# A change to a kernel

A Trainium2 kernel in Tile for eight cores. Each change is traced through the code before it is run; then its result is given, and at the end why.

## The inputs

From the reference program:

~~~python
kernel_name = 'mk_macaron_d1_jaxref_r8_0dc3fc'
~~~

The reference program's inputs, by name, type and shape, before any split over the cores:

~~~text
L0_attn_hidden_states: bfloat16 [16, 256, 128]
L0_attn_Wq: bfloat16 [128, 128]
L0_attn_Wk: bfloat16 [128, 128]
L0_attn_Wv: bfloat16 [128, 128]
L0_attn_Wo: bfloat16 [128, 128]
L0_ffn_gate_w: bfloat16 [8, 128]
L0_ffn_expert_bias: bfloat16 [8]
L0_ffn_w1: bfloat16 [8, 128, 352]
L0_ffn_w2: bfloat16 [8, 352, 128]
L0_ffn_w3: bfloat16 [8, 128, 352]
~~~

## The kernel

This version passes the check below.

~~~python
import numpy as np
import ml_dtypes
import concourse.tile as tile
import concourse.bass as bass
from concourse import mybir
from concourse.masks import make_identity
BF = mybir.dt.bfloat16
F32 = mybir.dt.float32
ACTF = mybir.ActivationFunctionType
ALU = mybir.AluOpType
AX = mybir.AxisListType
NE, D, HID = 8, 128, 352
KC = (128, 128, 96)
EPS = 1e-5
def input_shard_spec():
    return {"L0_attn_hidden_states": (("core_a", "core_b", "hbm"), None, None)}
def hid_cols(w, k):
    return w[:, k:256:2] if k < 2 else w[:, 256:352]
def kernel(tc, ins, outs):
    nc = tc.nc
    x_d = ins["L0_attn_hidden_states"]
    out = outs[0]
    V, S, G, T = nc.vector, nc.scalar, nc.gpsimd, nc.tensor
    mask_np = np.zeros((128, 4), np.float32)
    for p in range(128):
        mask_np[p, (p % 32) // 8] = 1.0
    mask_d = nc.inline_tensor(mask_np, name="headmask")
    with tc.sbuf_pool(name="const", bufs=1) as cp, tc.sbuf_pool(name="work", bufs=1) as wp, \
            tc.psum_pool(name="misc", bufs=1) as mp:
        xb = cp.tile([128, 4, D], BF, name="xb")
        nc.sync.dma_start(out=xb[:].rearrange("p (b c) d -> p b c d", b=2),
                          in_=x_d.rearrange("b (p c) d -> p b c d", c=2))
        gate = cp.tile([8, D], BF, name="gate")
        nc.scalar.dma_start(out=gate[:], in_=ins["L0_ffn_gate_w"][:, :])
        bias = cp.tile([128, NE], BF, name="bias")
        nc.scalar.dma_start(out=bias[:], in_=ins["L0_ffn_expert_bias"].rearrange("(o e) -> o e", o=1).to_broadcast([128, NE]))
        w1 = cp.tile([128, NE, HID], BF, name="w1")
        w3 = cp.tile([128, NE, HID], BF, name="w3")
        w2 = cp.tile([128, NE, 3, D], BF, name="w2")
        for lo, hi in ((0, 1), (1, 2), (2, 4), (4, 6), (6, 8)):
            for t, nm in ((w1, "L0_ffn_w1"), (w3, "L0_ffn_w3")):
                nc.sync.dma_start(out=t[:, lo:hi, :], in_=ins[nm][lo:hi, :, :].rearrange("e d h -> d e h"))
            nc.sync.dma_start(out=w2[:, lo:hi, 0:2, :],
                              in_=ins["L0_ffn_w2"][lo:hi, 0:256, :].rearrange("e (p k) d -> p e k d", k=2))
            nc.sync.dma_start(out=w2[0:96, lo:hi, 2, :],
                              in_=ins["L0_ffn_w2"][lo:hi, 256:352, :].rearrange("e p d -> p e d"))
        wqkvo = cp.tile([128, 4, D], BF, name="wqkvo")
        for i, nm in enumerate(("Wq", "Wk", "Wv", "Wo")):
            nc.sync.dma_start(out=wqkvo[:, i, :], in_=ins["L0_attn_" + nm][:, :])
        hmask = cp.tile([128, 4], F32, name="hmask")
        nc.scalar.dma_start(out=hmask[:], in_=mask_d[:, :])
        ident = cp.tile([128, 128], BF, name="ident")
        make_identity(nc, ident[:])
        vaug = cp.tile([128, 4, 16, 9], BF, name="vaug")
        G.memset(vaug[:, :, :, 8:9], 1.0)
        epst = cp.tile([128, 1], F32, name="epst")
        G.memset(epst[:], EPS)
        gT = cp.tile([128, NE], BF, name="gT")
        ps = mp.tile([128, 512], BF, name="ps", tag="m")
        T.transpose(ps[:, 0:8], gate[:], ident[0:8, 0:8])
        V.tensor_copy(gT[:], ps[:, 0:8])
        wT = cp.tile([128, 4, D], BF, name="wT")
        def ln_stats(x, tag):
            st = wp.tile([128, 4, 6], F32, name="st", tag=tag + "st")
            mv = wp.tile([128, 4, 2], F32, name="mv", tag=tag + "mv")
            for c in range(4):
                V.bn_stats(st[:, c, :], x[:, c, :])
                V.bn_aggr(mv[:, c, :], st[:, c, :])
            rstd = wp.tile([128, 4], F32, name="rstd", tag=tag + "rstd")
            S.activation(rstd[:], mv[:, :, 1], ACTF.Ln, bias=epst[:])
            S.activation(rstd[:], rstd[:], ACTF.Exp, scale=-0.5)
            return mv, rstd
        def ffn(x, tag):
            mv, rstd = ln_stats(x, tag)
            hi = wp.tile([128, 4, D], BF, name="hi", tag="hi")
            lo = wp.tile([128, 4, D], BF, name="lo", tag="lo")
            for c in range(4):
                V.tensor_scalar(hi[:, c, :], x[:, c, :], mv[:, c, 0:1], None, op0=ALU.subtract)
                V.scalar_tensor_tensor(lo[:, c, :], x[:, c, :], mv[:, c, 0:1], hi[:, c, :],
                                       op0=ALU.subtract, op1=ALU.subtract)
            hiT = wp.tile([128, 512], BF, name="hiT", tag="hiT")
            loT = wp.tile([128, 512], BF, name="loT", tag="loT")
            for src, dst in ((hi, hiT), (lo, loT)):
                pt = fp.tile([128, 512], BF, name="pt", tag="s")
                for c in range(4):
                    T.transpose(pt[:, c * 128:(c + 1) * 128], src[:, c, :], ident[:])
                S.copy(dst[:], pt[:])
            lg = fp.tile([128, 4, NE], F32, name="lg", tag="s")
            for c in range(4):
                T.matmul(lg[:, c, :], lhsT=hiT[:, c * 128:(c + 1) * 128], rhs=gT[:], start=True, stop=False)
                T.matmul(lg[:, c, :], lhsT=loT[:, c * 128:(c + 1) * 128], rhs=gT[:], start=False, stop=True)
            rb = rstd[:].unsqueeze(2).to_broadcast([128, 4, NE])
            z = wp.tile([128, 4, NE], F32, name="z", tag="z")
            V.tensor_tensor(z[:], lg[:], rb, op=ALU.mult)
            m = wp.tile([128, 4], F32, name="m", tag="m")
            V.tensor_reduce(m[:], z[:], axis=AX.X, op=ALU.max)
            V.tensor_tensor(z[:], z[:], m[:].unsqueeze(2).to_broadcast([128, 4, NE]), op=ALU.subtract)
            S.activation(z[:], z[:], ACTF.Exp)
            sm = wp.tile([128, 4], F32, name="sm", tag="sm")
            V.tensor_reduce(sm[:], z[:], axis=AX.X, op=ALU.add)
            V.reciprocal(sm[:], sm[:])
            V.tensor_tensor(z[:], z[:], sm[:].unsqueeze(2).to_broadcast([128, 4, NE]), op=ALU.mult)
            sel = wp.tile([128, 4, NE], F32, name="sel", tag="sel")
            V.tensor_tensor(sel[:], z[:], bias[:].unsqueeze(1).to_broadcast([128, 4, NE]), op=ALU.add)
            top = wp.tile([128, 4, 8], F32, name="top", tag="top")
            for c in range(4):
                V.max(top[:, c, :], sel[:, c, :])
            V.tensor_tensor(sel[:], sel[:], top[:, :, 1:2].to_broadcast([128, 4, NE]), op=ALU.is_ge)
            V.tensor_tensor(z[:], z[:], rb, op=ALU.mult)
            wgt = wp.tile([128, 4, NE], BF, name="wgt", tag="wgt")
            V.tensor_tensor(wgt[:], z[:], sel[:], op=ALU.mult)
            y = fp.tile([128, 4, D], F32, name="y", tag="y", bufs=1)
            for e in range(NE):
                sb = fp.tile([128, 512], F32, name="sb", tag="s")
                for c in range(4):
                    T.matmul(sb[:, c * 128:(c + 1) * 128],
                             lhsT=wgt[:, c, e:e + 1].to_broadcast([128, 128]), rhs=ident[:],
                             start=True, stop=True)
                xs = wp.tile([128, 512], BF, name="xs", tag="xs", bufs=3)
                V.tensor_tensor(xs[:], hiT[:], sb[:], op=ALU.mult)
                hs = []
                for k in range(3):
                    a = fp.tile([128, 512], F32, name="a", tag="ab", bufs=4)
                    b = fp.tile([128, 512], F32, name="b", tag="ab", bufs=4)
                    M = KC[k]
                    T.matmul(a[0:M, :], lhsT=hid_cols(w1[:, e, :], k), rhs=xs[:], start=True, stop=True)
                    T.matmul(b[0:M, :], lhsT=hid_cols(w3[:, e, :], k), rhs=xs[:], start=True, stop=True)
                    sl = wp.tile([128, 512], BF, name="sl", tag="sl", bufs=4)
                    S.activation(sl[0:M, :], a[0:M, :], ACTF.Silu)
                    h = wp.tile([128, 512], BF, name="h", tag="h", bufs=6)
                    V.tensor_tensor(h[0:M, :], sl[0:M, :], b[0:M, :], op=ALU.mult)
                    hs.append(h)
                for k in range(3):
                    M = KC[k]
                    for c in range(4):
                        T.matmul(y[:, c, :], lhsT=hs[k][0:M, c * 128:(c + 1) * 128], rhs=w2[0:M, e, k, :],
                                 start=(e == 0 and k == 0 and c == 0), stop=(e == NE - 1 and k == 2),
                                 skip_group_check=True)
            return y
        x1 = wp.tile([128, 4, D], F32, name="x1")
        with tc.psum_pool(name="ffn1", bufs=2, reuse_waits="tile") as fp:
            y = ffn(xb, "f1")
            for c in range(4):
                V.scalar_tensor_tensor(x1[:, c, :], y[:, c, :], 0.5, xb[:, c, :], op0=ALU.mult, op1=ALU.add)
        ps = mp.tile([128, 512], BF, name="ps", tag="m")
        for i in range(4):
            T.transpose(ps[:, i * 128:(i + 1) * 128], wqkvo[:, i, :], ident[:])
        V.tensor_copy(wT[:], ps[:])
        x2 = wp.tile([128, 4, D], F32, name="x2")
        with tc.psum_pool(name="attn", bufs=3, reuse_waits="tile") as ap_:
            mv, rstd = ln_stats(x1, "at")
            xh = wp.tile([128, 4, D], BF, name="xh")
            xhT = wp.tile([128, 512], BF, name="xhT")
            pt = ap_.tile([128, 512], BF, name="pt", tag="o", bufs=1)
            for c in range(4):
                V.tensor_scalar(xh[:, c, :], x1[:, c, :], mv[:, c, 0:1], rstd[:, c:c + 1],
                                op0=ALU.subtract, op1=ALU.mult)
                T.transpose(pt[:, c * 128:(c + 1) * 128], xh[:, c, :], ident[:])
            S.copy(xhT[:], pt[:])
            kT = wp.tile([128, 512], BF, name="kT")
            qm = wp.tile([128, 4, 512], BF, name="qm")
            pk = ap_.tile([128, 1024], F32, name="pk", tag="S")
            T.matmul(pk[:, 0:512], lhsT=wT[:, 1, :], rhs=xhT[:], start=True, stop=True)
            T.matmul(pk[:, 512:1024], lhsT=wT[:, 0, :], rhs=xhT[:], start=True, stop=True)
            S.copy(kT[:], pk[:, 0:512])
            for j in range(4):
                V.tensor_scalar(qm[:, j, :], pk[:, 512:1024], hmask[:, j:j + 1], None, op0=ALU.mult)
            pv = ap_.tile([128, 4, D], F32, name="pv", tag="S")
            for c in range(4):
                T.matmul(pv[:, c, :], lhsT=xhT[:, c * 128:(c + 1) * 128], rhs=wT[:, 2, :], start=True, stop=True)
            S.copy(vaug[:, :, :, 0:8], pv[:].rearrange("p c (h d) -> p c h d", d=8))
            for b in range(2):
                o = ap_.tile([128, 2, 16, 9], F32, name="o", tag="o", bufs=1)
                first = True
                for jp in range(2):
                    for gp in range(2):
                        pts = []
                        for tci in range(2):
                            sp = ap_.tile([128, 2, 512], F32, name="sp", tag="S")
                            for gi in range(2):
                                g = gp * 2 + gi
                                r = slice(32 * g, 32 * g + 32)
                                T.matmul(sp[:, gi, :], lhsT=kT[r, b * 256 + tci * 128: b * 256 + tci * 128 + 128],
                                         rhs=qm[r, 2 * jp:2 * jp + 2, b * 256:(b + 1) * 256], start=True, stop=True)
                            pe = wp.tile([128, 2, 2, 256], BF, name="pe", tag="pe", bufs=6)
                            S.activation(pe[:].rearrange("p a b c -> p a (b c)"), sp[:], ACTF.Exp, scale=float(1 / np.sqrt(8)))
                            pts.append(pe)
                        for gi in range(2):
                            for jj in range(2):
                                h = 4 * (gp * 2 + gi) + 2 * jp + jj
                                for sc in range(2):
                                    for tci in range(2):
                                        T.matmul(o[:, sc, h, :], lhsT=pts[tci][:, gi, jj, sc * 128:(sc + 1) * 128],
                                                 rhs=vaug[:, 2 * b + tci, h, :], start=first, stop=tci == 1,
                                                 skip_group_check=True)
                                        first = False
                rl = wp.tile([128, 2, 16, 1], F32, name="rl", tag="rl", bufs=2)
                V.reciprocal(rl[:], o[:, :, :, 8:9])
                ao = wp.tile([128, 2, 16, 8], BF, name="ao", tag="ao", bufs=2)
                V.tensor_tensor(ao[:].rearrange("p a h d -> p (a h) d"), o[:].rearrange("p a h d -> p (a h) d")[:, :, 0:8],
                                rl[:].rearrange("p a h d -> p (a h) d").to_broadcast([128, 32, 8]), op=ALU.mult)
                pt = mp.tile([128, 256], BF, name="pt2", tag="m")
                for sc in range(2):
                    T.transpose(pt[:, sc * 128:(sc + 1) * 128], ao[:, sc, :, :].rearrange("p h d -> p (h d)"), ident[:])
                aoT = wp.tile([128, 256], BF, name="aoT", tag="aoT", bufs=2)
                V.tensor_copy(aoT[:], pt[:])
                py = mp.tile([128, 2, D], F32, name="py", tag="m")
                for sc in range(2):
                    T.matmul(py[:, sc, :], lhsT=aoT[:, sc * 128:(sc + 1) * 128], rhs=wT[:, 3, :], start=True, stop=True)
                V.tensor_tensor(x2[:, 2 * b:2 * b + 2, :], py[:], x1[:, 2 * b:2 * b + 2, :], op=ALU.add)
        mine = wp.tile([128, 4, D], BF, name="mine")
        with tc.psum_pool(name="ffn2", bufs=2, reuse_waits="tile") as fp:
            y = ffn(x2, "f2")
            V.scalar_tensor_tensor(mine[:], y[:], 0.5, x2[:], op0=ALU.mult, op1=ALU.add)
        every = wp.tile([128, 8, 512], BF, name="every")
        with tc.collective(replica_groups=[list(range(8))], shared_outs=[every[:]], sems=1) as cc:
            (recv,) = cc.sems
            cc.remote_dma_broadcast_einops(every[:], mine[:].rearrange("p c d -> p (c d)"), remote_sem=recv, repeat="R p f -> S p R f")
            cc.wait_inc(recv, 16, acquire=[every[:]])
        ov = out.rearrange("(r b) (p c) d -> r p b c d", b=2, c=2)
        ev = every[:].rearrange("p r (b c d) -> p r b c d", b=2, c=2)
        for r in range(8):
            nc.sync.dma_start(out=ov[r], in_=ev[:, r])
~~~

## The check

Each version is built for the chip and then run in the instruction-level simulator with its race detector on. The run must end, and the outputs must be finite and agree with the reference within bounds. A version can fail by a data race, a semaphore race, a deadlock, NaN or inf, wrong values, a read of memory that it has not written, or a refusal by the build. The simulator fills memory that was never written with NaN and refuses most reads of bytes that still belong to an earlier tile. Tile gives a tile its slot at its first write; tiles of one tag take their slots in the order in which the code first writes them, while other ready work may be reordered; a deadlock over slots is found when the kernel is built.

## Change 1, to the kernel above

~~~diff
--- before.py
+++ after.py
@@ -1,223 +1,423 @@
 import numpy as np
-import ml_dtypes
 import concourse.tile as tile
 import concourse.bass as bass
 from concourse import mybir
 from concourse.masks import make_identity
 BF = mybir.dt.bfloat16
 F32 = mybir.dt.float32
+I32 = mybir.dt.int32
 ACTF = mybir.ActivationFunctionType
 ALU = mybir.AluOpType
 AX = mybir.AxisListType
+ET = mybir.EngineType
 NE, D, HID = 8, 128, 352
 KC = (128, 128, 96)
 EPS = 1e-5
+LNEXP = "natural_log_exp_and_others"
 def input_shard_spec():
     return {"L0_attn_hidden_states": (("core_a", "core_b", "hbm"), None, None)}
-def hid_cols(w, k):
-    return w[:, k:256:2] if k < 2 else w[:, 256:352]
+def constants():
+    t = np.zeros((128, 30), np.float32)
+    for p in range(128):
+        t[p, (p % 32) // 8] = 1.0
+        t[p, 4:12] = np.arange(8) - 100
+        t[p, 12:20] = 8.0 ** np.arange(8)
+        t[p, 20] = p if p < 8 else 0
+        for e in range(8):
+            t[p, 21 + e] = 1.0 if p < e else (-100.0 if p == e else 0.0)
+        t[p, 29] = 1.0
+    return t
+def drive(main, side, every=1):
+    for _ in main:
+        for _ in range(every):
+            next(side, None)
+    for _ in side:
+        pass
 def kernel(tc, ins, outs):
     nc = tc.nc
     x_d = ins["L0_attn_hidden_states"]
     out = outs[0]
     V, S, G, T = nc.vector, nc.scalar, nc.gpsimd, nc.tensor
-    mask_np = np.zeros((128, 4), np.float32)
-    for p in range(128):
-        mask_np[p, (p % 32) // 8] = 1.0
-    mask_d = nc.inline_tensor(mask_np, name="headmask")
+    tab_d = nc.inline_tensor(constants(), name="ctab")
     with tc.sbuf_pool(name="const", bufs=1) as cp, tc.sbuf_pool(name="work", bufs=1) as wp, \
-            tc.psum_pool(name="misc", bufs=1) as mp:
+            tc.psum_pool(name="ps", bufs=1, reuse_waits="tile") as pp_, \
+            tc.manual_schedule(engines={ET.PE, ET.DVE, ET.Activation}):
+        nbufs = {"S": 3, "a": 2, "m": 1, "o": 1, "y": 1}
+        turn = [0]
+        def bank(shape, dt, tags):
+            turn[0] += 1
+            tag = tags[turn[0] % len(tags)]
+            return pp_.tile(shape, dt, name="ps_" + tag, tag=tag, bufs=nbufs[tag])
+        S.preload_act_table_set(LNEXP)
         xb = cp.tile([128, 4, D], BF, name="xb")
         nc.sync.dma_start(out=xb[:].rearrange("p (b c) d -> p b c d", b=2),
                           in_=x_d.rearrange("b (p c) d -> p b c d", c=2))
         gate = cp.tile([8, D], BF, name="gate")
         nc.scalar.dma_start(out=gate[:], in_=ins["L0_ffn_gate_w"][:, :])
+        tab = cp.tile([128, 30], F32, name="tab")
+        nc.scalar.dma_start(out=tab[:], in_=tab_d[:, :])
         bias = cp.tile([128, NE], BF, name="bias")
         nc.scalar.dma_start(out=bias[:], in_=ins["L0_ffn_expert_bias"].rearrange("(o e) -> o e", o=1).to_broadcast([128, NE]))
         w1 = cp.tile([128, NE, HID], BF, name="w1")
         w3 = cp.tile([128, NE, HID], BF, name="w3")
         w2 = cp.tile([128, NE, 3, D], BF, name="w2")
-        for lo, hi in ((0, 1), (1, 2), (2, 4), (4, 6), (6, 8)):
+        for lo, hi_ in ((0, 4), (4, 8)):
             for t, nm in ((w1, "L0_ffn_w1"), (w3, "L0_ffn_w3")):
-                nc.sync.dma_start(out=t[:, lo:hi, :], in_=ins[nm][lo:hi, :, :].rearrange("e d h -> d e h"))
-            nc.sync.dma_start(out=w2[:, lo:hi, 0:2, :],
-                              in_=ins["L0_ffn_w2"][lo:hi, 0:256, :].rearrange("e (p k) d -> p e k d", k=2))
-            nc.sync.dma_start(out=w2[0:96, lo:hi, 2, :],
-                              in_=ins["L0_ffn_w2"][lo:hi, 256:352, :].rearrange("e p d -> p e d"))
+                nc.sync.dma_start(out=t[:, lo:hi_, :], in_=ins[nm][lo:hi_, :, :].rearrange("e d h -> d e h"))
+            nc.sync.dma_start(out=w2[:, lo:hi_, 0:2, :],
+                              in_=ins["L0_ffn_w2"][lo:hi_, 0:256, :].rearrange("e (p k) d -> p e k d", k=2))
+            nc.sync.dma_start(out=w2[0:96, lo:hi_, 2, :],
+                              in_=ins["L0_ffn_w2"][lo:hi_, 256:352, :].rearrange("e p d -> p e d"))
         wqkvo = cp.tile([128, 4, D], BF, name="wqkvo")
         for i, nm in enumerate(("Wq", "Wk", "Wv", "Wo")):
             nc.sync.dma_start(out=wqkvo[:, i, :], in_=ins["L0_attn_" + nm][:, :])
-        hmask = cp.tile([128, 4], F32, name="hmask")
-        nc.scalar.dma_start(out=hmask[:], in_=mask_d[:, :])
         ident = cp.tile([128, 128], BF, name="ident")
         make_identity(nc, ident[:])
-        vaug = cp.tile([128, 4, 16, 9], BF, name="vaug")
-        G.memset(vaug[:, :, :, 8:9], 1.0)
         epst = cp.tile([128, 1], F32, name="epst")
         G.memset(epst[:], EPS)
-        gT = cp.tile([128, NE], BF, name="gT")
-        ps = mp.tile([128, 512], BF, name="ps", tag="m")
-        T.transpose(ps[:, 0:8], gate[:], ident[0:8, 0:8])
-        V.tensor_copy(gT[:], ps[:, 0:8])
+        cb = cp.tile([128, 30], BF, name="cb")
+        G.tensor_copy(cb[:], tab[:])
+        hmask = tab[:, 0:4]
+        iota = tab[:, 4:12]
+        pow8 = tab[:, 12:20]
+        ecol = cb[:, 20:21]
+        tri = cb[:, 21:29]
+        ones = cb[:, 29:30]
+        Pm, us, w8, sT = [], [], [], []
+        for b in range(2):
+            for lst, n, nm in ((Pm, 8, "Pm"), (us, 1, "us"), (w8, 1, "w8"), (sT, 256, "sT")):
+                t = cp.tile([128, n], BF, name="%s%d" % (nm, b))
+                G.memset(t[:], 0.0)
+                lst.append(t)
+        vaug = [cp.tile([128, 2, 16, 9], BF, name="vaug%d" % b) for b in range(2)]
+        for b in range(2):
+            G.memset(vaug[b][:, :, :, 8:9], 1.0)
+        gT = cp.tile([128, 2, NE], BF, name="gT")
         wT = cp.tile([128, 4, D], BF, name="wT")
-        def ln_stats(x, tag):
-            st = wp.tile([128, 4, 6], F32, name="st", tag=tag + "st")
-            mv = wp.tile([128, 4, 2], F32, name="mv", tag=tag + "mv")
-            for c in range(4):
+        hiT = [wp.tile([128, 256], BF, name="hiT%d" % b) for b in range(2)]
+        xs2 = [wp.tile([128, 256], BF, name="xs%d" % i) for i in range(2)]
+        hb = [wp.tile([128, 256], BF, name="hb%d" % k) for k in range(3)]
+        x1 = [wp.tile([128, 2, D], F32, name="x1_%d" % b) for b in range(2)]
+        x2 = [wp.tile([128, 2, D], F32, name="x2_%d" % b) for b in range(2)]
+        kT = [wp.tile([128, 256], BF, name="kT%d" % b) for b in range(2)]
+        qm = [wp.tile([128, 4, 256], BF, name="qm%d" % b) for b in range(2)]
+        mine = [wp.tile([128, 2, D], BF, name="mine%d" % b) for b in range(2)]
+        ofin = [None, None]
+        def copy(eng):
+            return S.copy if eng is S else eng.tensor_copy
+        def rsqrt(var, n, tag):
+            v = wp.tile([128, n], F32, name="nv", tag=tag + "nv")
+            y = wp.tile([128, n], F32, name="ny", tag=tag + "ny")
+            t = wp.tile([128, n], F32, name="nt", tag=tag + "nt")
+            G.tensor_scalar(v[:], var, EPS, None, op0=ALU.add)
+            G.tensor_scalar(y[:].bitcast(I32), v[:].bitcast(I32), -0.5, 1597463007.0, op0=ALU.mult, op1=ALU.add)
+            for _ in range(3):
+                G.tensor_tensor(t[:], y[:], y[:], op=ALU.mult)
+                G.tensor_tensor(t[:], t[:], v[:], op=ALU.mult)
+                G.tensor_scalar(t[:], t[:], -0.5, 1.5, op0=ALU.mult, op1=ALU.add)
+                G.tensor_tensor(y[:], y[:], t[:], op=ALU.mult)
+            return y
+        def ln_stats(x, n, tag):
+            st = wp.tile([128, n, 6], F32, name="st", tag=tag + "st")
+            mv = wp.tile([128, n, 2], F32, name="mv", tag=tag + "mv")
+            for c in range(n):
                 V.bn_stats(st[:, c, :], x[:, c, :])
+            for c in range(n):
                 V.bn_aggr(mv[:, c, :], st[:, c, :])
-            rstd = wp.tile([128, 4], F32, name="rstd", tag=tag + "rstd")
-            S.activation(rstd[:], mv[:, :, 1], ACTF.Ln, bias=epst[:])
-            S.activation(rstd[:], rstd[:], ACTF.Exp, scale=-0.5)
-            return mv, rstd
-        def ffn(x, tag):
-            mv, rstd = ln_stats(x, tag)
-            hi = wp.tile([128, 4, D], BF, name="hi", tag="hi")
-            lo = wp.tile([128, 4, D], BF, name="lo", tag="lo")
-            for c in range(4):
+            return mv
+        def gate_prep(tags):
+            gs = cp.tile([8, 1], F32, name="gs")
+            V.tensor_reduce(gs[:], gate[:], axis=AX.X, op=ALU.add)
+            V.tensor_scalar(gs[:], gs[:], 1.0 / D, None, op0=ALU.mult)
+            gh = cp.tile([8, 2, D], BF, name="gh")
+            V.tensor_scalar(gh[:, 0, :], gate[:], gs[:], None, op0=ALU.subtract)
+            V.scalar_tensor_tensor(gh[:, 1, :], gate[:], gs[:], gh[:, 0, :], op0=ALU.subtract, op1=ALU.subtract)
+            pg = bank([128, 2, NE], BF, tags)
+            for i in range(2):
+                T.transpose(pg[:, i, :], gh[:, i, :], ident[0:8, 0:8])
+            V.tensor_copy(gT[:], pg[:])
+        def router(x, bs, exact, key, tags, ev, res):
+            n = 2 * len(bs)
+            c_ = range(n)
+            def bc(t):
+                return t.unsqueeze(2).to_broadcast([128, n, NE])
+            def transposes(srcs, dst):
+                pt = bank([128, len(srcs) * 128], BF, tags)
+                for i, s in enumerate(srcs):
+                    T.transpose(pt[:, i * 128:(i + 1) * 128], s, ident[:])
+                copy(ev)(dst, pt[:])
+            if exact:
+                xT = wp.tile([128, 512], BF, name="xT", tag=key + "xT")
+                transposes([x[:, c, :] for c in c_], xT[:])
+                gate_prep(tags)
+            else:
+                xh = wp.tile([128, n, D], BF, name="xh", tag=key + "xh")
+                xl = wp.tile([128, n, D], BF, name="xl", tag=key + "xl")
+                V.tensor_copy(xh[:], x[:])
+                V.tensor_tensor(xl[:], x[:], xh[:], op=ALU.subtract)
+                xT = wp.tile([128, 512], BF, name="xT", tag=key + "xT")
+                yield
+                transposes([xh[:, c, :] for c in c_] + [xl[:, c, :] for c in c_], xT[:])
+            mv = ln_stats(x, n, key)
+            if exact:
+                rstd = wp.tile([128, n], F32, name="rstd", tag=key + "rs")
+                S.activation(rstd[:], mv[:, :, 1], ACTF.Ln, bias=epst[:])
+                S.activation(rstd[:], rstd[:], ACTF.Exp, scale=-0.5)
+            else:
+                rstd = rsqrt(mv[:, :, 1], n, key)
+            hi = wp.tile([128, n, D], BF, name="hi", tag=key + "hi")
+            for c in c_:
                 V.tensor_scalar(hi[:, c, :], x[:, c, :], mv[:, c, 0:1], None, op0=ALU.subtract)
-                V.scalar_tensor_tensor(lo[:, c, :], x[:, c, :], mv[:, c, 0:1], hi[:, c, :],
-                                       op0=ALU.subtract, op1=ALU.subtract)
-            hiT = wp.tile([128, 512], BF, name="hiT", tag="hiT")
-            loT = wp.tile([128, 512], BF, name="loT", tag="loT")
-            for src, dst in ((hi, hiT), (lo, loT)):
-                pt = fp.tile([128, 512], BF, name="pt", tag="s")
-                for c in range(4):
-                    T.transpose(pt[:, c * 128:(c + 1) * 128], src[:, c, :], ident[:])
-                S.copy(dst[:], pt[:])
-            lg = fp.tile([128, 4, NE], F32, name="lg", tag="s")
-            for c in range(4):
-                T.matmul(lg[:, c, :], lhsT=hiT[:, c * 128:(c + 1) * 128], rhs=gT[:], start=True, stop=False)
-                T.matmul(lg[:, c, :], lhsT=loT[:, c * 128:(c + 1) * 128], rhs=gT[:], start=False, stop=True)
-            rb = rstd[:].unsqueeze(2).to_broadcast([128, 4, NE])
-            z = wp.tile([128, 4, NE], F32, name="z", tag="z")
-            V.tensor_tensor(z[:], lg[:], rb, op=ALU.mult)
-            m = wp.tile([128, 4], F32, name="m", tag="m")
-            V.tensor_reduce(m[:], z[:], axis=AX.X, op=ALU.max)
-            V.tensor_tensor(z[:], z[:], m[:].unsqueeze(2).to_broadcast([128, 4, NE]), op=ALU.subtract)
-            S.activation(z[:], z[:], ACTF.Exp)
-            sm = wp.tile([128, 4], F32, name="sm", tag="sm")
-            V.tensor_reduce(sm[:], z[:], axis=AX.X, op=ALU.add)
-            V.reciprocal(sm[:], sm[:])
-            V.tensor_tensor(z[:], z[:], sm[:].unsqueeze(2).to_broadcast([128, 4, NE]), op=ALU.mult)
-            sel = wp.tile([128, 4, NE], F32, name="sel", tag="sel")
-            V.tensor_tensor(sel[:], z[:], bias[:].unsqueeze(1).to_broadcast([128, 4, NE]), op=ALU.add)
-            top = wp.tile([128, 4, 8], F32, name="top", tag="top")
-            for c in range(4):
+            yield
+            lg = bank([128, n, NE], F32, tags)
+            terms = [(0, 0), (0, 1)] + ([] if exact else [(n, 0)])
+            for c in c_:
+                for i, (off, j) in enumerate(terms):
+                    T.matmul(lg[:, c, :], lhsT=xT[:, (c + off) * 128:(c + off + 1) * 128], rhs=gT[:, j, :],
+                             start=i == 0, stop=i == len(terms) - 1)
+            m = wp.tile([128, n], F32, name="m", tag=key + "m")
+            V.tensor_reduce(m[:], lg[:], axis=AX.X, op=ALU.max)
+            ez = wp.tile([128, n, NE], F32, name="ez", tag=key + "ez")
+            z = wp.tile([128, n, NE], F32, name="z", tag=key + "z")
+            V.tensor_tensor(z[:], lg[:], bc(m[:]), op=ALU.subtract)
+            V.tensor_tensor(z[:], z[:], bc(rstd[:]), op=ALU.mult)
+            yield
+            S.activation(ez[:], z[:], ACTF.Exp)
+            if key != "r0":
+                S.preload_act_table(ACTF.Silu)
+            for j, b in enumerate(bs):
+                transposes([hi[:, 2 * j + c, :] for c in range(2)], hiT[b][:])
+            sm = wp.tile([128, n], F32, name="sm", tag=key + "sm")
+            V.tensor_reduce(sm[:], ez[:], axis=AX.X, op=ALU.add)
+            sel = wp.tile([128, n, NE], F32, name="sel", tag=key + "sel")
+            for c in c_:
+                V.scalar_tensor_tensor(sel[:, c, :], bias[:], sm[:, c:c + 1], ez[:, c, :], op0=ALU.mult, op1=ALU.add)
+            top = wp.tile([128, n, 8], F32, name="top", tag=key + "top")
+            for c in c_:
                 V.max(top[:, c, :], sel[:, c, :])
-            V.tensor_tensor(sel[:], sel[:], top[:, :, 1:2].to_broadcast([128, 4, NE]), op=ALU.is_ge)
-            V.tensor_tensor(z[:], z[:], rb, op=ALU.mult)
-            wgt = wp.tile([128, 4, NE], BF, name="wgt", tag="wgt")
-            V.tensor_tensor(wgt[:], z[:], sel[:], op=ALU.mult)
-            y = fp.tile([128, 4, D], F32, name="y", tag="y", bufs=1)
-            for e in range(NE):
-                sb = fp.tile([128, 512], F32, name="sb", tag="s")
-                for c in range(4):
-                    T.matmul(sb[:, c * 128:(c + 1) * 128],
-                             lhsT=wgt[:, c, e:e + 1].to_broadcast([128, 128]), rhs=ident[:],
-                             start=True, stop=True)
-                xs = wp.tile([128, 512], BF, name="xs", tag="xs", bufs=3)
-                V.tensor_tensor(xs[:], hiT[:], sb[:], op=ALU.mult)
-                hs = []
-                for k in range(3):
-                    a = fp.tile([128, 512], F32, name="a", tag="ab", bufs=4)
-                    b = fp.tile([128, 512], F32, name="b", tag="ab", bufs=4)
-                    M = KC[k]
-                    T.matmul(a[0:M, :], lhsT=hid_cols(w1[:, e, :], k), rhs=xs[:], start=True, stop=True)
-                    T.matmul(b[0:M, :], lhsT=hid_cols(w3[:, e, :], k), rhs=xs[:], start=True, stop=True)
-                    sl = wp.tile([128, 512], BF, name="sl", tag="sl", bufs=4)
-                    S.activation(sl[0:M, :], a[0:M, :], ACTF.Silu)
-                    h = wp.tile([128, 512], BF, name="h", tag="h", bufs=6)
-                    V.tensor_tensor(h[0:M, :], sl[0:M, :], b[0:M, :], op=ALU.mult)
-                    hs.append(h)
+            mk = wp.tile([128, n, NE], BF, name="mk", tag=key + "mk")
+            V.tensor_tensor(mk[:], sel[:], top[:, :, 1:2].to_broadcast([128, n, NE]), op=ALU.is_ge)
+            rr = wp.tile([128, n], F32, name="rr", tag=key + "rr")
+            V.reciprocal(rr[:], sm[:])
+            V.tensor_tensor(rr[:], rr[:], rstd[:], op=ALU.mult)
+            yield
+            pc = bank([8, 2], F32, tags)
+            for j in range(len(bs)):
+                for c in range(2):
+                    T.matmul(pc[:, j:j + 1], lhsT=mk[:, 2 * j + c, :], rhs=ones, start=c == 0, stop=c == 1)
+            for j, b in enumerate(bs):
+                V.tensor_scalar(us[b][0:8, :], pc[:, j:j + 1], 0.5, None, op0=ALU.is_gt)
+            wgt = wp.tile([128, n, NE], BF, name="wgt", tag=key + "wgt")
+            for c in c_:
+                V.scalar_tensor_tensor(wgt[:, c, :], ez[:, c, :], rr[:, c:c + 1], mk[:, c, :], op0=ALU.mult, op1=ALU.mult)
+            yield
+            px = bank([8, 2], F32, tags)
+            for j, b in enumerate(bs):
+                T.matmul(px[:, j:j + 1], lhsT=tri, rhs=us[b][:], start=True, stop=True)
+            ps = bank([8, n * 128], BF, tags)
+            for c in c_:
+                T.transpose(ps[:, c * 128:(c + 1) * 128], wgt[:, c, :], ident[:])
+            junk = wp.tile([8, 8], F32, name="junk", tag=key + "junk")
+            for j, b in enumerate(bs):
+                with nc.allow_low_precision(reason="powers of eight"):
+                    V.scalar_tensor_tensor(junk[:], iota[0:8, :], px[:, j:j + 1], pow8[0:8, :],
+                                           op0=ALU.is_equal, op1=ALU.mult, accum_out=w8[b][0:8, :])
+                V.tensor_scalar(Pm[b][0:8, :], iota[0:8, :], px[:, j:j + 1], None, op0=ALU.is_equal)
+            for j, b in enumerate(bs):
+                copy(ev)(sT[b][0:8, :], ps[:, j * 256:(j + 1) * 256])
+            yield
+            pl = bank([1, 4], F32, tags)
+            for j, b in enumerate(bs):
+                T.matmul(pl[:, 2 * j:2 * j + 1], lhsT=w8[b][:], rhs=ecol, start=True, stop=True)
+                T.matmul(pl[:, 2 * j + 1:2 * j + 2], lhsT=us[b][:], rhs=ones, start=True, stop=True)
+            li = wp.tile([1, 4], I32, name="li", tag=key + "li")
+            V.tensor_copy(li[:, 0:n], pl[:, 0:n])
+            for j, b in enumerate(bs):
+                res[b] = li[0:1, 2 * j:2 * j + 2]
+        why = "expert numbers and their count, made on chip from one-hot rows"
+        def scaled(b, i, tags):
+            sb = bank([128, 256], F32, tags)
+            T.matmul(sb[:], lhsT=Pm[b][:, i:i + 1].to_broadcast([128, 128]), rhs=sT[b][:], start=True, stop=True)
+            V.tensor_tensor(xs2[i % 2][:], hiT[b][:], sb[:], op=ALU.mult)
+        def ffn(b, li, tags, yout):
+            W = nc.values_load(li[:, 0:1], engines=[ET.PE], min_val=0, max_val=8 ** 8 - 1,
+                               skip_runtime_bounds_check_because=why)
+            nu = nc.values_load(li[:, 1:2], engines=[ET.PE, ET.DVE, ET.Activation], min_val=0, max_val=8,
+                                skip_runtime_bounds_check_because=why)
+            ids = [(W >> (3 * i)) & 7 for i in range(8)]
+            y = bank([128, 2, D], F32, ["y"])
+            yout.append(y)
+            def mm2(e, k, first):
+                M = KC[k]
+                for c in range(2):
+                    T.matmul(y[:, c, :], lhsT=hb[k][0:M, c * 128:(c + 1) * 128],
+                             rhs=w2[0:M, bass.ds(e, 1), k, :].rearrange("p o d -> p (o d)"),
+                             start=first and k == 0 and c == 0, stop=True, skip_group_check=True)
+            def block(i):
                 for k in range(3):
                     M = KC[k]
-                    for c in range(4):
-                        T.matmul(y[:, c, :], lhsT=hs[k][0:M, c * 128:(c + 1) * 128], rhs=w2[0:M, e, k, :],
-                                 start=(e == 0 and k == 0 and c == 0), stop=(e == NE - 1 and k == 2),
-                                 skip_group_check=True)
-            return y
-        x1 = wp.tile([128, 4, D], F32, name="x1")
-        with tc.psum_pool(name="ffn1", bufs=2, reuse_waits="tile") as fp:
-            y = ffn(xb, "f1")
-            for c in range(4):
-                V.scalar_tensor_tensor(x1[:, c, :], y[:, c, :], 0.5, xb[:, c, :], op0=ALU.mult, op1=ALU.add)
-        ps = mp.tile([128, 512], BF, name="ps", tag="m")
+                    ab = bank([128, 2, 256], F32, tags)
+                    for j, w in enumerate((w1, w3)):
+                        wk = w[:, bass.ds(ids[i], 1), k:256:2] if k < 2 else w[:, bass.ds(ids[i], 1), 256:352]
+                        T.matmul(ab[0:M, j, :], lhsT=wk.rearrange("p o d -> p (o d)"), rhs=xs2[i % 2][:], start=True, stop=True)
+                    if k == 0 and i < 7:
+                        scaled(b, i + 1, tags)
+                    if i > 0:
+                        mm2(ids[i - 1], k, i == 1)
+                    sl = wp.tile([128, 256], BF, name="sl", tag="sl", bufs=3)
+                    S.activation(sl[0:M, :], ab[0:M, 0, :], ACTF.Silu)
+                    V.tensor_tensor(hb[k][0:M, :], sl[0:M, :], ab[0:M, 1, :], op=ALU.mult)
+            yield
+            block(0)
+            yield
+            block(1)
+            yield
+            for i in range(2, NE):
+                with tc.If(nu > i):
+                    block(i)
+                yield
+            last = ((W << 3) >> (nu * 3)) & 7
+            for k in range(3):
+                mm2(last, k, False)
+        def prep(b, y, tags, ev):
+            V.scalar_tensor_tensor(x1[b][:], y[:], 0.5, xb[:, 2 * b:2 * b + 2, :], op0=ALU.mult, op1=ALU.add)
+            mv = ln_stats(x1[b], 2, "at%d" % b)
+            rstd = rsqrt(mv[:, :, 1], 2, "at%d" % b)
+            yield
+            xn = wp.tile([128, 2, D], BF, name="xn", tag="xn", bufs=2)
+            pt = bank([128, 256], BF, tags)
+            for c in range(2):
+                V.tensor_scalar(xn[:, c, :], x1[b][:, c, :], mv[:, c, 0:1], rstd[:, c:c + 1], op0=ALU.subtract, op1=ALU.mult)
+                T.transpose(pt[:, c * 128:(c + 1) * 128], xn[:, c, :], ident[:])
+            xnT = wp.tile([128, 256], BF, name="xnT", tag="xnT", bufs=2)
+            copy(ev)(xnT[:], pt[:])
+            yield
+            pq = bank([128, 512], F32, tags)
+            T.matmul(pq[:, 0:256], lhsT=wT[:, 0, :], rhs=xnT[:], start=True, stop=True)
+            T.matmul(pq[:, 256:512], lhsT=wT[:, 1, :], rhs=xnT[:], start=True, stop=True)
+            qT = wp.tile([128, 256], BF, name="qT", tag="qT", bufs=2)
+            V.tensor_copy(qT[:], pq[:, 0:256])
+            copy(ev)(kT[b][:], pq[:, 256:512])
+            for j in range(4):
+                V.tensor_scalar(qm[b][:, j, :], qT[:], hmask[:, j:j + 1], None, op0=ALU.mult)
+            yield
+            pv = bank([128, 2, D], F32, tags)
+            for c in range(2):
+                T.matmul(pv[:, c, :], lhsT=xnT[:, c * 128:(c + 1) * 128], rhs=wT[:, 2, :], start=True, stop=True)
+            V.tensor_copy(vaug[b][:, :, :, 0:8], pv[:].rearrange("p c (h d) -> p c h d", d=8))
+        def attn(b):
+            o = bank([128, 2, 16, 9], F32, ["o"])
+            ofin[b] = o
+            prev = None
+            def pv(st):
+                n, pts = st
+                for gi in range(2):
+                    for jj in range(2):
+                        h = 4 * (n % 2 * 2 + gi) + 2 * (n // 2) + jj
+                        for sc in range(2):
+                            for tci in range(2):
+                                T.matmul(o[:, sc, h, :], lhsT=pts[tci][gi][:, jj, sc * 128:(sc + 1) * 128],
+                                         rhs=vaug[b][:, tci, h, :], start=n == 0 and gi == 0 and jj == 0 and sc == 0 and tci == 0,
+                                         stop=tci == 1, skip_group_check=True)
+            for n in range(4):
+                jp, gp = n // 2, n % 2
+                pts = [[None] * 2, [None] * 2]
+                for tci in range(2):
+                    for gi in range(2):
+                        g = gp * 2 + gi
+                        r = slice(32 * g, 32 * g + 32)
+                        sp = bank([128, 2, 256], F32, ["S"])
+                        T.matmul(sp[:], lhsT=kT[b][r, tci * 128: tci * 128 + 128],
+                                 rhs=qm[b][r, 2 * jp:2 * jp + 2, :], start=True, stop=True)
+                        pe = wp.tile([128, 2, 256], BF, name="pe", tag="pe", bufs=12)
+                        S.activation(pe[:], sp[:], ACTF.Exp, scale=float(1 / np.sqrt(8)))
+                        pts[tci][gi] = pe
+                    if tci == 0:
+                        if prev is not None:
+                            pv(prev)
+                        yield
+                prev = (n, pts)
+                yield
+            pv(prev)
+        def tail(b, tags, ev):
+            o = ofin[b]
+            rl = wp.tile([128, 2, 16, 1], F32, name="rl", tag="rl", bufs=2)
+            V.reciprocal(rl[:], o[:, :, :, 8:9])
+            ao = wp.tile([128, 2, 16, 8], BF, name="ao", tag="ao", bufs=2)
+            V.tensor_tensor(ao[:].rearrange("p a h d -> p (a h) d"), o[:].rearrange("p a h d -> p (a h) d")[:, :, 0:8],
+                            rl[:].rearrange("p a h d -> p (a h) d").to_broadcast([128, 32, 8]), op=ALU.mult)
+            yield
+            pt = bank([128, 256], BF, tags)
+            for sc in range(2):
+                T.transpose(pt[:, sc * 128:(sc + 1) * 128], ao[:, sc, :, :].rearrange("p h d -> p (h d)"), ident[:])
+            aoT = wp.tile([128, 256], BF, name="aoT", tag="aoT", bufs=2)
+            copy(ev)(aoT[:], pt[:])
+            yield
+            py = bank([128, 2, D], F32, tags)
+            for sc in range(2):
+                T.matmul(py[:, sc, :], lhsT=aoT[:, sc * 128:(sc + 1) * 128], rhs=wT[:, 3, :], start=True, stop=True)
+            V.tensor_tensor(x2[b][:], py[:], x1[b][:], op=ALU.add)
+        def chain(*gens):
+            for g in gens:
+                yield from g
+        wide = ["S", "S", "S", "a", "a"]
+        r1 = {}
+        for _ in router(xb, [0, 1], True, "r1", ["m", "o", "S"], S, r1):
+            pass
+        ys = []
+        pw = bank([128, 512], BF, ["o"])
+        f0 = ffn(0, r1[0], wide, ys)
+        next(f0)
+        scaled(0, 0, wide)
+        next(f0)
         for i in range(4):
-            T.transpose(ps[:, i * 128:(i + 1) * 128], wqkvo[:, i, :], ident[:])
-        V.tensor_copy(wT[:], ps[:])
-        x2 = wp.tile([128, 4, D], F32, name="x2")
-        with tc.psum_pool(name="attn", bufs=3, reuse_waits="tile") as ap_:
-            mv, rstd = ln_stats(x1, "at")
-            xh = wp.tile([128, 4, D], BF, name="xh")
-            xhT = wp.tile([128, 512], BF, name="xhT")
-            pt = ap_.tile([128, 512], BF, name="pt", tag="o", bufs=1)
-            for c in range(4):
-                V.tensor_scalar(xh[:, c, :], x1[:, c, :], mv[:, c, 0:1], rstd[:, c:c + 1],
-                                op0=ALU.subtract, op1=ALU.mult)
-                T.transpose(pt[:, c * 128:(c + 1) * 128], xh[:, c, :], ident[:])
-            S.copy(xhT[:], pt[:])
-            kT = wp.tile([128, 512], BF, name="kT")
-            qm = wp.tile([128, 4, 512], BF, name="qm")
-            pk = ap_.tile([128, 1024], F32, name="pk", tag="S")
-            T.matmul(pk[:, 0:512], lhsT=wT[:, 1, :], rhs=xhT[:], start=True, stop=True)
-            T.matmul(pk[:, 512:1024], lhsT=wT[:, 0, :], rhs=xhT[:], start=True, stop=True)
-            S.copy(kT[:], pk[:, 0:512])
-            for j in range(4):
-                V.tensor_scalar(qm[:, j, :], pk[:, 512:1024], hmask[:, j:j + 1], None, op0=ALU.mult)
-            pv = ap_.tile([128, 4, D], F32, name="pv", tag="S")
-            for c in range(4):
-                T.matmul(pv[:, c, :], lhsT=xhT[:, c * 128:(c + 1) * 128], rhs=wT[:, 2, :], start=True, stop=True)
-            S.copy(vaug[:, :, :, 0:8], pv[:].rearrange("p c (h d) -> p c h d", d=8))
-            for b in range(2):
-                o = ap_.tile([128, 2, 16, 9], F32, name="o", tag="o", bufs=1)
-                first = True
-                for jp in range(2):
-                    for gp in range(2):
-                        pts = []
-                        for tci in range(2):
-                            sp = ap_.tile([128, 2, 512], F32, name="sp", tag="S")
-                            for gi in range(2):
-                                g = gp * 2 + gi
-                                r = slice(32 * g, 32 * g + 32)
-                                T.matmul(sp[:, gi, :], lhsT=kT[r, b * 256 + tci * 128: b * 256 + tci * 128 + 128],
-                                         rhs=qm[r, 2 * jp:2 * jp + 2, b * 256:(b + 1) * 256], start=True, stop=True)
-                            pe = wp.tile([128, 2, 2, 256], BF, name="pe", tag="pe", bufs=6)
-                            S.activation(pe[:].rearrange("p a b c -> p a (b c)"), sp[:], ACTF.Exp, scale=float(1 / np.sqrt(8)))
-                            pts.append(pe)
-                        for gi in range(2):
-                            for jj in range(2):
-                                h = 4 * (gp * 2 + gi) + 2 * jp + jj
-                                for sc in range(2):
-                                    for tci in range(2):
-                                        T.matmul(o[:, sc, h, :], lhsT=pts[tci][:, gi, jj, sc * 128:(sc + 1) * 128],
-                                                 rhs=vaug[:, 2 * b + tci, h, :], start=first, stop=tci == 1,
-                                                 skip_group_check=True)
-                                        first = False
-                rl = wp.tile([128, 2, 16, 1], F32, name="rl", tag="rl", bufs=2)
-                V.reciprocal(rl[:], o[:, :, :, 8:9])
-                ao = wp.tile([128, 2, 16, 8], BF, name="ao", tag="ao", bufs=2)
-                V.tensor_tensor(ao[:].rearrange("p a h d -> p (a h) d"), o[:].rearrange("p a h d -> p (a h) d")[:, :, 0:8],
-                                rl[:].rearrange("p a h d -> p (a h) d").to_broadcast([128, 32, 8]), op=ALU.mult)
-                pt = mp.tile([128, 256], BF, name="pt2", tag="m")
-                for sc in range(2):
-                    T.transpose(pt[:, sc * 128:(sc + 1) * 128], ao[:, sc, :, :].rearrange("p h d -> p (h d)"), ident[:])
-                aoT = wp.tile([128, 256], BF, name="aoT", tag="aoT", bufs=2)
-                V.tensor_copy(aoT[:], pt[:])
-                py = mp.tile([128, 2, D], F32, name="py", tag="m")
-                for sc in range(2):
-                    T.matmul(py[:, sc, :], lhsT=aoT[:, sc * 128:(sc + 1) * 128], rhs=wT[:, 3, :], start=True, stop=True)
-                V.tensor_tensor(x2[:, 2 * b:2 * b + 2, :], py[:], x1[:, 2 * b:2 * b + 2, :], op=ALU.add)
-        mine = wp.tile([128, 4, D], BF, name="mine")
-        with tc.psum_pool(name="ffn2", bufs=2, reuse_waits="tile") as fp:
-            y = ffn(x2, "f2")
-            V.scalar_tensor_tensor(mine[:], y[:], 0.5, x2[:], op0=ALU.mult, op1=ALU.add)
-        every = wp.tile([128, 8, 512], BF, name="every")
-        with tc.collective(replica_groups=[list(range(8))], shared_outs=[every[:]], sems=1) as cc:
-            (recv,) = cc.sems
-            cc.remote_dma_broadcast_einops(every[:], mine[:].rearrange("p c d -> p (c d)"), remote_sem=recv, repeat="R p f -> S p R f")
-            cc.wait_inc(recv, 16, acquire=[every[:]])
-        ov = out.rearrange("(r b) (p c) d -> r p b c d", b=2, c=2)
-        ev = every[:].rearrange("p r (b c d) -> p r b c d", b=2, c=2)
-        for r in range(8):
-            nc.sync.dma_start(out=ov[r], in_=ev[:, r])
+            T.transpose(pw[:, i * 128:(i + 1) * 128], wqkvo[:, i, :], ident[:])
+        S.copy(wT[:], pw[:])
+        for _ in range(7):
+            next(f0)
+        f1 = ffn(1, r1[1], wide, ys)
+        next(f1, None)
+        next(f0, None)
+        scaled(1, 0, wide)
+        next(f1)
+        p0 = prep(0, ys[0], ["m", "o"], S)
+        drive(f1, p0)
+        S.preload_act_table_set(LNEXP)
+        drive(attn(0), prep(1, ys[1], ["m", "a", "a"], V))
+        r2 = {}
+        drive(attn(1), chain(tail(0, ["m", "a", "a"], V), router(x2[0], [0], False, "r0", ["m", "a", "a"], V, r2)))
+        S.preload_act_table(ACTF.Silu)
+        ys = []
+        f0 = ffn(0, r2[0], wide, ys)
+        next(f0)
+        scaled(0, 0, wide)
+        t1 = tail(1, ["m", "o"], V)
+        next(t1)
+        next(t1)
+        q1 = router(x2[1], [1], False, "r2", ["m", "o"], V, r2)
+        side = chain(t1, q1)
+        side_left = 4
+        for _ in f0:
+            if side_left:
+                next(side, None)
+                side_left -= 1
+        S.preload_act_table_set(LNEXP)
+        V.scalar_tensor_tensor(mine[0][:], ys[0][:], 0.5, x2[0][:], op0=ALU.mult, op1=ALU.add)
+        for _ in side:
+            pass
+        f1 = ffn(1, r2[1], wide, ys)
+        next(f1)
+        scaled(1, 0, wide)
+        for _ in f1:
+            pass
+        V.scalar_tensor_tensor(mine[1][:], ys[1][:], 0.5, x2[1][:], op0=ALU.mult, op1=ALU.add)
+        ov = out.rearrange("(r b) (p c) d -> b r p c d", b=2, c=2)
+        for b in range(2):
+            every = wp.tile([128, 8, 256], BF, name="every%d" % b)
+            with tc.collective(replica_groups=[list(range(8))], shared_outs=[every[:]], sems=1) as cc:
+                (recv,) = cc.sems
+                cc.remote_dma_broadcast_einops(every[:], mine[b][:].rearrange("p c d -> p (c d)"), remote_sem=recv, repeat="R p f -> S p R f")
+                cc.wait_inc(recv, 16, acquire=[every[:]])
+            ev_ = every[:].rearrange("p r (c d) -> p r c d", c=2)
+            for r in range(8):
+                nc.sync.dma_start(out=ov[b, r], in_=ev_[:, r])
~~~

### Trace

1. The diff, hunk by hunk.
- Constants: `headmask` becomes one table `tab` [128,30], with bf16 copy `cb`. It holds head masks, `iota` (0..7 minus 100), powers of eight, expert numbers, a triangular matrix and ones.
- PSUM: one pool `ps` with tags S×3, a×2, m×1, o×1, y×1, under `tc.manual_schedule(engines={PE, DVE, Activation})`.
- Weight loads: two groups of four experts.
- Per-batch SBUF tiles: `Pm`, `us`, `w8`, `sT`, `hiT`, `xs2`, `hb`, `x1`, `x2`, `kT`, `qm`, `vaug`, `mine`.
- `rsqrt` on GpSimd; the router emits a list of used experts in `li`.
- `ffn` loads registers `W` and `nu`, indexes the weights dynamically and puts experts 2..7 under `tc.If`.
- `prep`, `attn` and `tail` become generators interleaved by `drive`.
- The collective and output stores are split by batch.

2. PSUM space. 3+2+1+1+1 = 8 tiles. The largest is [128,2,256] F32 = 2048 bytes, one bank; `o` is 288×4 = 1152 bytes; `pw` is 1024 bytes. The eight banks hold the pool exactly.

3. Expert list. `px[e]` is the number of used experts below e, minus 100 if e is used. `iota` matches only for used e, at its position. Suppose experts 1, 4 and 6 are used: `px` is -100, -99, -98 at those rows, so `w8` is 1, 8, 64, and W = 1 + 32 + 384 = 417. The shifts give 1, 4, 6. Unused e have px ≥ 0, which matches no entry of -100..-93. Rows 8..127 of `us` and `w8` are zero from `G.memset(t[:], 0.0)`, so contractions over 128 partitions read defined bytes. W ≤ 8^8 - 1 = 2^24 - 1, exact in fp32. Powers of eight and -100 are exact in bf16, and the `accum_out` into bf16 sits under `allow_low_precision`.

4. Last expert. With nu = 3, `((W << 3) >> 9) & 7` equals `(W >> 6) & 7`, entry 2. Top-2 selection makes nu at least 2, so blocks 0 and 1 always run. `hb` then holds block nu-1's result. No stale expert is contracted.

5. Accumulation in `y`. `start=first and k == 0 and c == 0` is true once, in block 1. The Trainium skill (PSUM) states that a first matmul clears the has-written bits of its whole bank on the quadrants it writes. Here it writes 128 partitions, so c = 1 overwrites at its first matmul, and later experts add. The `o` bank uses the same pattern. Both close.

6. GpSimd operands: `rsqrt` reads `mv`, in SBUF, and writes SBUF tiles. No GpSimd instruction names a PSUM tile, so PSUM access by that engine does not arise.

7. Single-buffer tag `o` at the attention overlap. Does `attn(1)` write its `o` before `tail(0)` reads the old one? First trip of `attn(1)`: n = 0, tci = 0, `prev is None`, yield. The side generator then runs `V.reciprocal(rl[:], o[:, :, :, 8:9])` and the multiply, the last reads of batch 0's `o`. `pv(prev)` first writes the new `o` on the third trip. The order closes here.

8. Single-buffer tag `y`, first feed-forward. Yields of `ffn`: 1 after the register loads, 2 after block 0, 3 after block 1, 4..9 after the conditional blocks, then the final `mm2`. For f0: one `next`, `scaled`, a second `next` (block 0), seven more (yields 3..9); `next(f0, None)` emits the last `mm2`. Batch 0's y is then complete but unread.

9. For f1: `next(f1, None)` emits loads, `scaled(1, 0, wide)` follows, and `next(f1)` emits block 0, which has no `mm2` because `if i > 0` is false. Then `p0 = prep(0, ys[0], ["m", "o"], S)` only creates a generator; none of its body has run. Who reads batch 0's y? Only the first segment of `prep`: `V.scalar_tensor_tensor(x1[b][:], y[:], 0.5, ...)`.

10. `drive(f1, p0)`: `for _ in main:` advances f1 before `next(side, None)`. The first trip therefore emits block 1 of f1 in full, including `mm2(ids[0], k, True)`, the first write of batch 1's y. Only afterwards is p0 advanced and the read of batch 0's y emitted. Tag `y` has `nbufs["y"]` = 1, so the new y can take its slot only after that read.

11. Can the read still overtake? DVE order as written in block 1: `scaled` for `xs2[0]`, the `hb[0]`, `hb[1]` and `hb[2]` products, then the read of old y. The `hb[0]` product writes a buffer that `mm2(ids[0], 0, True)` reads first, so it must follow that matmul. That matmul needs the slot; the slot needs the read; the read stands behind the `hb[0]` product on DVE. The cycle is PE `mm2` → DVE read of old y → DVE `hb[0]` → PE `mm2`. The Trainium skill (PSUM) calls the VectorE queue strict FIFO, so the chip does not break it. The escape would be a scheduler hoisting the read, but DVE and PE are both named in `tc.manual_schedule`, which by its name keeps the written order. Its implementation is not printed.

12. Is the same trap set elsewhere for y? In the second phase, f0's y follows batch 1's first y, read by `prep(1, ...)` during `attn(0)`, long before. The second f1 follows `V.scalar_tensor_tensor(mine[0][:], ys[0][:], ...)`, emitted before `ffn(1, ...)`. Both close. Only the first hand-over from f0 to f1 is in the wrong order.

13. Other rotating tags. `wide` tiles S and a are read by ACT or DVE directly after their matmuls within a block. `pe` has 12 buffers against at most 8 live (four of `prev`, up to four new). `pw` on `o` is read by `S.copy(wT[:], pw[:])` before the next `o` tile. `t1` reads `o` in its first segment before taking `o` for later tiles. These close.

14. Weighing. Selection arithmetic, bank capacity and accumulation flags hold up. The `y` hand-over gives a cycle on written order, independent of data: one slot, a new first write emitted before the old tile's last read, with `hb[0]` tying the two engines. It would be met at the build as a deadlock over slots. The remaining doubt is whether the builder may move the DVE read ahead despite the manual schedule. The forecast is deadlock.

Verdict before the run: it deadlocks (chance of passing: 8 in 100).

### Result

The version deadlocked.

~~~text
concourse.bass_interp.DeadlockException: Deadlock detected!
Tile ps_y_528 (needed by I-565, InstMatmult from kernel.py::253) is waiting for a slot of tag 'y' of pool 'ps' (bufs=1); all of that tag's slots are held by ps_y_298.
If the tiles on a line above must be live at the same time, raise bufs= for their tag or give some of them another tag.
Core 0, ins I-566, InstMatmult from kernel.py::253 deadlocked waiting for instruction I-565, InstMatmult from kernel.py::253 to start in instruction I-566
Core 0, ins I-569, InstTensorTensor from kernel.py::269 deadlocked waiting for instruction I-565, InstMatmult from kernel.py::253 to complete in instruction I-569
Core 0, ins I-569, InstTensorTensor from kernel.py::269 deadlocked waiting for instruction I-566, InstMatmult from kernel.py::253 to complete in instruction I-569
Core 0, ins I-571, InstMatmult from kernel.py::262 deadlocked waiting for instruction I-566, InstMatmult from kernel.py::253 to start in instruction I-571
Core 0, ins I-572, InstMatmult from kernel.py::262 deadlocked waiting for instruction I-571, InstMatmult from kernel.py::262 to start in instruction I-572
Core 0, ins I-573, InstMatmult from kernel.py::253 deadlocked waiting for instruction I-565, InstMatmult from kernel.py::253 to start in instruction I-573
Core 0, ins I-573, InstMatmult from kernel.py::253 deadlocked waiting for instruction I-572, InstMatmult from kernel.py::262 to start in instruction I-573
Core 0, ins I-574, InstMatmult from kernel.py::253 deadlocked waiting for instruction I-566, InstMatmult from concourse/ke
~~~

## Trying a fix

Steps 10 and 11 found it: `ps_y_528`, needed by I-565, waits for `ps_y_298`, and the tensor-tensor I-569 waits for I-565 and I-566. The repair must emit the old tile's read in `prep` before `drive` starts block 1; the bank count permits no second slot.

~~~diff
--- before.py
+++ after.py
@@ -382,4 +382,5 @@
         next(f1)
         p0 = prep(0, ys[0], ["m", "o"], S)
+        next(p0)
         drive(f1, p0)
         S.preload_act_table_set(LNEXP)
~~~

`next(p0)` emits the only read of batch 0's `y` after f1's block 0 and before block 1, so the slot is free for the first `mm2`. That segment takes no PSUM tile, so the total stays at eight banks. The later `prep` segments move one block earlier and use `m` and `o`, whose earlier tiles are already read. The main risk is a second fault in the conditional blocks or the router that the deadlock hid; a pass is likely. Chance of passing: 80 in 100.

The patched version passed the check.

The run confirms that the emission order was the fault and shows no second fault behind it; the patched version was not run on a chip. The patch cures the fault. It gives up placing the first segment of `prep`, statistics included, behind block 1's DVE work. The cause's "permits no second slot" holds only with the other tags unchanged: `S` could give up one of its three buffers, an untested alternative.

## Why change 1 failed

The rule that decides the case is that a tile takes its slot at its first write, in the order in which the code writes the tiles of one tag; it comes from the check's text. A generator emits nothing until it is advanced. That PE and DVE keep the written order is read from the name of `tc.manual_schedule`, whose code is not printed. The printed waits agree for PE; no printed line shows the old `y`'s read waiting on DVE behind I-569, so that link rests on the written order and on the patched run.

Before the change no such hand-over existed: each feed-forward opened its own pool, and its `y` was read right after the call, before any other `y` was written.

On a chip. The build stops while the instructions are being ordered, so no program exists and nothing reaches a chip.

The trace in hindsight. The forecast was right. Step 10 decided it, and step 11 closed the cycle.

One count is wrong. Step 13 says "at most 8 live (four of `prev`, up to four new)"; in written order `pv(prev)` follows only two new `pe` tiles, so the peak is 6, still within 12. Step 1 also lists `xs2` and `hb` among the per-batch tiles; both batches share them, `xs2` by the parity of the block and `hb` by `k`.

Step 11 left open whether the scheduler could hoist the read; the result settles that it did not. Step 12's claim that the other `y` hand-overs close fits the patched version, which changes only this one.

To carry over. When generators are interleaved by hand under a manual schedule and share a tag with one buffer, check at each hand-over that the old tile's last read is emitted before the new tile's first write, or at least that nothing which waits for that write stands ahead of the read on its engine: creating a generator emits nothing, and a driver that advances the main generator first emits its whole segment.
